# A change to a kernel

A Trainium2 kernel in raw Bass. Each change is traced through the code before it is run; then its result is given, and at the end why.

## The inputs

From the reference program:

~~~python
kernel_name = 'mk_adj_resnorm_d4_adj_r2_a13b54'
~~~

The reference program's inputs, by name, type and shape:

~~~text
x: float32 [4096, 128]
adj: float32 [4096, 4096]
L0_gnn_t: float32 [1]
L0_gnn_alpha: float32 [1]
L0_gnn_W: float32 [128, 128]
L0_gnn_b: float32 [128]
L1_gnn_W_msg: float32 [128, 128]
L1_gnn_b_msg: float32 [128]
L1_gnn_W_ih: float32 [384, 128]
L1_gnn_W_hh: float32 [384, 128]
L1_gnn_b_ih: float32 [384]
L1_gnn_b_hh: float32 [384]
L2_gnn_weight: float32 [128, 128]
L2_gnn_att_src: float32 [1, 4, 32]
L2_gnn_att_dst: float32 [1, 4, 32]
L2_gnn_bias: float32 [128]
L3_gnn_W: float32 [128, 128]
L3_gnn_B: float32 [128]
L3_gnn_mu: float32 [1]
L3_gnn_sigma: float32 [1]
~~~

## The kernel

This version passes the check below. Parts that the changes do not touch are left out, as marked.

~~~python
import concourse.bass as bass
from concourse import mybir
from contextlib import ExitStack
P = 128
N = 4096
F = 128
NT = N // P
CH = 512
NCH = N // CH
TPC = CH // P
TPB = 4
NBLK = NT // TPB
BW = TPB * CH
RING = 4
HEADS = 4
FO = F // HEADS
NTAU = 4
KEPT = NBLK // 2
EPS = 1e-5
CUTOFF = 0.5
TINY = 2.0 ** -60
W0T, WMT, WIT, WHT, W2T, W2N, W3N, WEND = 0, 128, 256, 640, 1024, 1152, 1280, 1408
C_BM, C_BI, C_BH, C_AD, C_AS, C_DG, CEND = 0, 1, 4, 7, 8, 9, 41
R_B0, R_B2, R_B3, R_AL, R_MU, R_SG, REND = 0, 128, 256, 384, 385, 386, 387
LN_EXP = "natural_log_exp_and_others"
HEAD_ORDER = (3, 2, 1, 0)
MASKED = 3
HALF = 2
ODD = NT // 2
PER_L0, PER_L1, PER_L2, PER_L3 = 23, 21, 17, 18
def half_masked(nt):
    return nt % 2 == 1
def masked_squares(nt):
    return sum(1 + half_masked(i) for i in range(nt + 1))
class Order:
    def __init__(self, eng, sem):
        self.eng, self.sem, self.base, self.k = eng, sem, 0, 0
    def step(self, ins):
        ins.then_inc(self.sem, 1)
        self.k += 1
    def settle(self):
        self.eng.wait_ge(self.sem, self.base + self.k)
    def enter(self, c, first, per):
        self.start, self.per = self.base + self.k, per
        self.base, self.k = self.start + (c - first) * per, 0
    def leave(self, iterations):
        assert self.k == self.per, (self.k, self.per)
        self.base, self.k = self.start + iterations * self.per, 0
def gnn_layers_kernel(nc, adjT, adj, x_nat, x_T, wpack, cpack, rpack, out):
    fp32 = mybir.dt.float32
    ALU = mybir.AluOpType
    ACT = mybir.ActivationFunctionType
    ctx = ExitStack()
    with ctx:
        def sb(name, shape):
            return ctx.enter_context(nc.sbuf_tensor(name, shape, fp32))
        def sem(name):
            return ctx.enter_context(nc.semaphore(name))
        xa = sb("xa", [P, N])
        xb = sb("xb", [P, N])
        xt = sb("xt", [P, N])
        gat = sb("gat", [P, N])
        ring = sb("ring", [P, RING, TPB, CH])
        work = sb("work", [P, 2 * NTAU * HEADS * CH])
        tau = work[:, 0:NTAU * HEADS * CH].rearrange("p (b h q) -> p b h q", b=NTAU, h=HEADS)
        tau2 = work[:, NTAU * HEADS * CH:].rearrange("p (b h q) -> p b h q", b=NTAU, h=HEADS)
        rowacc = work[:, 0:BW]
        inv = work[:, :].rearrange("p (s w) -> p s w", s=NBLK)
        kr = work[:, 0:KEPT * BW].rearrange("p (s w) -> p s w", s=KEPT)
        ky = work[:, KEPT * BW:].rearrange("p (s w) -> p s w", s=KEPT)
        s_dram = nc.dram_tensor("s_kept", (NCH * KEPT, P, BW), fp32).ap()
# ... lines 72 to 123 left out
        ps = ctx.enter_context(nc.psum_tensor("ps", [P, 8, CH], fp32))
        bank = [ps[:, i, :] for i in range(8)]
        def tiles(ap):
            return ap.rearrange("p (t f) -> p t f", t=TPC)
        def by_head(ap):
            return ap.rearrange("p (a f) -> p a f", f=FO)
        def chunk(c):
            return bass.ds(c * CH, CH)
        def sum_bank(c):
            return ps[:, bass.ds(c, 1), :].rearrange("p a q -> p (a q)")
        s_wp, s_cp, s_rp, s_xt, s_xt_rest = (sem("in_" + n) for n in ("weights", "columns", "rows", "xT", "xT_rest"))
        x_parts = (0, N // 8, N // 4, N // 2, N)
        s_xa = [sem(f"in_x_{i}") for i in range(RING)]
        blk_in = [sem(f"block_in_{s}") for s in range(RING)]
        s_ident, s_ones, s_bc_ps, s_bc, s_att, s_wd_ps, s_wd, s_consts, s_dt, s_dy0, s_dy1, s_dsig, s_sdg = (
            sem(n) for n in ("ident", "ones", "rows_spread", "rows_kept", "att_masked", "wd_product", "wd_kept",
                             "consts", "diag_cut", "diag_seed", "diag_inverse", "diag_s", "diag_kept"))
        dve_order, act_order = sem("dve_order"), sem("act_order")
        l0_mult, l0_sum, l0_fold, l0_acc_taken, l0_mixed, l0_deg, l0_proj, l0_var, l0_seed, l0_norm, l0_tr, \
            l0_xt_kept, l0_x_kept = (sem("l0_" + n) for n in (
                "block_multiplied", "block_summed", "rows_folded", "acc_taken", "mixed", "degree", "projected",
                "variance", "rstd_seed", "normed", "transposed", "xT_kept", "x_kept"))
        kp_cut, kp_seed, kp_inv, kp_s = (sem("kept_" + n) for n in ("cut", "seed", "inverse", "s"))
        kp_out = [sem(f"kept_stored_{j}") for j in range(KEPT)]
        kp_in = [sem(f"kept_loaded_{j}") for j in range(KEPT)]
        l1_mult, l1_acc_taken, l1_msg_ps, l1_msg, l1_rz, l1_n_ps, l1_gates, l1_npre, l1_n, l1_pre, l1_pre_tr, l1_var, \
            l1_seed, l1_norm, l1_tr, l1_xt, l1_xt_kept, l1_x_kept, l1_g_ps, l1_exps, l1_g = (
                sem("l1_" + n) for n in (
                    "block_multiplied", "acc_taken", "message_product", "message", "rz_products", "n_products", "gates",
                    "n_argument", "n", "residual", "residual_transposed", "variance", "rstd_seed", "normed",
                    "transposed", "xT_staged", "xT_kept", "x_kept", "g_products", "exps", "g_kept"))
        l2_d, l2_vnext, l2_v, l2_tau, l2_sq_g, l2_low, l2_mult, l2_acc_taken, l2_tail_tr, l2_var, l2_seed, l2_rstd, \
            l2_norm, l2_tr, l2_xt, l2_x_kept, l2_h_ps, l2_h = (sem("l2_" + n) for n in (
                "d_spread", "v_next", "v_live", "tau", "squared_pool", "low_complete", "tile_multiplied",
                "acc_taken", "tail_transposed", "variance", "rstd_seed", "rstd", "normed", "transposed",
                "xT_staged", "x_kept", "h_product", "h_kept"))
        l2_den_taken, l2_low_taken, l2_consts, l2_a_sq, l2_c_sq, l2_den_tr, l2_rden = (
            sem("l2_" + n) for n in ("denominators_taken", "low_taken", "constants", "a_squared", "c_squared",
                                     "denominators_transposed", "denominators_inverted"))
        s_sel = sem("selections")
        l3_diag, l3_rest_in = sem("l3_diagonal_part"), sem("l3_rest")
        l3_cut, l3_seed, l3_inv, l3_s, l3_mult, l3_acc_taken, l3_tr, l3_var, l3_rseed, l3_norm, l3_stored = (
            sem("l3_" + n) for n in ("cut", "seed", "inverse", "s", "block_multiplied", "acc_taken", "transposed",
                                     "variance", "rstd_seed", "normed", "stored"))
        def block_loaded(eng, layer, c, b):
            eng.wait_ge(blk_in[b % RING], 16 * (NBLK // RING * (layer * NCH + c) + b // RING + 1))
        block = ctx.enter_context(nc.Block())
        @block.sync
        def _(sp):
            def load(src, c, b):
                sp.dma_start(ring[:, b % RING, :, :].rearrange("p t q -> p (t q)"),
                             src[bass.ds(c * NBLK + b, 1)].rearrange("a p w -> (a p) w")).then_inc(blk_in[b % RING], 16)
            for b in range(RING):
                q = slice(x_parts[b], x_parts[b + 1])
                sp.dma_start(xa[:, q], x_nat[:, q]).then_inc(s_xa[b], 16)
                load(adjT, 0, b)
            sp.dma_start(rp[:, :], rpack).then_inc(s_rp, 16)
            sp.dma_start(cp[:, :], cpack).then_inc(s_cp, 16)
            sp.dma_start(wp[:, :], wpack).then_inc(s_wp, 16)
            def layer0(c, b):
                sp.wait_ge(l0_mult, c * NBLK + (b - RING + 1))
                sp.wait_ge(l0_sum, c * NBLK + (b - RING + 1))
                load(adjT, c, b)
            for b in range(RING, NBLK):
                layer0(0, b)
                if b == RING + 1:
                    sp.dma_start(xt[:, 0:2 * CH], x_T[:, 0:2 * CH]).then_inc(s_xt, 16)
            with sp.Fori(1, NCH) as c:
                for b in range(NBLK):
                    layer0(c, b)
            for b in range(RING):
                sp.wait_ge(l0_mult, NCH * NBLK - RING + b + 1)
                sp.wait_ge(l0_sum, NCH * NBLK - RING + b + 1)
                load(adjT, 0, b)
            def layer1(c, b):
                if b % 2:
                    sp.wait_ge(kp_cut, c * NBLK + (b - RING + 1))
                sp.wait_ge(l1_mult, c * NBLK + (b - RING + 1))
                load(adjT, c, b)
# ... lines 203 to 212 left out
            def layer2(c, b):
                sp.wait_ge(l2_mult, c * NT + (b - RING + 1) * TPB)
                load(adj, c, b)
            for b in range(RING, NBLK):
# ... lines 217 to 220 left out
            def load_r(c, j):
                sp.dma_start(ring[:, j, :, :].rearrange("p t q -> p (t q)"),
                             adjT[bass.ds(c * NBLK + 2 * j, 1)].rearrange("a p w -> (a p) w")).then_inc(blk_in[j], 16)
            def load_s(c, b):
                sp.dma_start(inv[:, b, :], s_dram[bass.ds(c * KEPT + b // 2, 1)].rearrange("a p w -> (a p) w"))\
                    .then_inc(kp_in[b // 2], 16)
            for j in range(RING):
                sp.wait_ge(l2_mult, NCH * NT - (RING - 1 - j) * TPB)
                load_r(0, j)
            for j in range(KEPT):
                sp.wait_ge(kp_out[j], 16 * NCH)
            sp.wait_ge(l2_mult, NCH * NT)
            for b in range(1, NBLK, 2):
                load_s(0, b)
            def layer3(c):
                for b in range(NBLK):
                    if b % 2 == 0:
                        sp.wait_ge(l3_inv, c * KEPT + (b // 2 + 1))
                        load_r(c + 1, b // 2)
                    else:
                        sp.wait_ge(l3_mult, c * NBLK + (b + 1))
                        load_s(c + 1, b)
            def store(c):
                sp.wait_ge(l3_norm, c + 1)
                sp.dma_start(out[:, chunk(c)], stage[:, :]).then_inc(l3_stored, 16)
# ... lines 246 to 253 left out
        def _(pool):
# ... lines 255 to 269 left out
            def square(c, first=False):
                for nt in range(NT):
                    k = 2 if half_masked(nt) else 3
                    pool.wait_ge(l2_tau, (c * NT + (nt + 1)) * HEADS)
                    if not (first and nt < NTAU):
                        pool.wait_ge(l2_mult, c * NT + (nt - NTAU + 1))
                    a = ring[:, nt // TPB % RING, nt % TPB, :]
                    nc.gpsimd.tensor_tensor(tau2[:, nt % NTAU, 0:k, :], tau[:, nt % NTAU, 0:k, :],
                                            a.unsqueeze(1).broadcast_to([P, k, CH]), ALU.mult).then_inc(l2_sq_g, 1)
            for j in range(KEPT):
                pool.wait_ge(kp_out[j], 16 * NCH)
# ... lines 281 to 283 left out
            def l3_rest(c, first=False):
                if not first:
                    pool.wait_ge(l3_var, c)
                at = sdg[:, bass.ds(c * TPC, TPC)].unsqueeze(2).broadcast_to([P, TPC, F])
                nc.gpsimd.tensor_tensor(tiles(t0[:, :]), tiles(xt[:, chunk(c)]), at, ALU.mult).then_inc(l3_diag, 1)
                pool.wait_ge(l3_diag, c + 1)
                nc.gpsimd.tensor_tensor(t1[:, :], t0[:, :], xb[:, chunk(c)], ALU.add).then_inc(l3_rest_in, 1)
# ... lines 291 to 297 left out
        def _(pe):
            mm = nc.tensor.matmul
            def transpose(dst, src_, done):
                for t in range(TPC):
                    last = nc.tensor.transpose(dst[:, t * P:(t + 1) * P], src_[:, t * P:(t + 1) * P], ident[:, :])
                last.then_inc(done, 1)
            def setup():
                pe.wait_ge(s_rp, 16)
                pe.wait_ge(s_ones, 1)
                mm(bank[1][:, 0:REND], ones[0:1, :], rp[0:1, :], start=True, stop=True).then_inc(s_bc_ps, 1)
                pe.wait_ge(s_wp, 16)
                pe.wait_ge(s_att, 1)
                mm(bank[2], wp[:, W2N:W2N + F], attd[:, :, :].rearrange("p h m -> p (h m)"), start=True, stop=True)
                mm(bank[3][:, 0:2 * HEADS], wp[:, W2N:W2N + F], atts[:, :], start=True, stop=True).then_inc(s_wd_ps, 1)
                pe.wait_ge(s_ident, 2)
            def products(layer, x, c, b, done):
                for t in range(TPB):
                    jt = b * TPB + t
                    last = mm(bank[0], x[:, jt * P:(jt + 1) * P], ring[:, b % RING, t, :],
                              start=(jt == 0), stop=(jt == NT - 1))
                last.then_inc(done, 1)
            def l0_degree(c):
                pe.wait_ge(l0_fold, c + 1)
                for t in range(TPC):
                    last = mm(bank[2][:, t:t + 1], rows[:, t * P:(t + 1) * P], ones[:, 0:1], start=True, stop=True)
                last.then_inc(l0_deg, 1)
            def l0_project(c):
                pe.wait_ge(l0_mixed, c + 1)
                for t in range(TPC):
                    last = mm(bank[1][:, t * P:(t + 1) * P], agg2[:, t * P:(t + 1) * P], wp[:, W0T:W0T + F],
                              start=True, stop=True)
                last.then_inc(l0_proj, 1)
            def l0_transpose(c, first):
                if not first:
                    pe.wait_ge(l0_xt_kept, c)
                pe.wait_ge(l0_norm, c + 1)
                transpose(bank[3], stage, l0_tr)
            def l0_chunk(c, tail, first_tail=False):
                for b in range(NBLK):
# ... lines 337 to 339 left out
                    if tail and b == 0:
                        pe.wait_ge(l0_acc_taken, c)
                    if not tail and b < RING:
                        pe.wait_ge(s_xa[b], 16)
                    products(0, xa, c, b, l0_mult)
                    if not tail and b == RING + 1:
                        setup()
                    if tail and b == 0:
# ... lines 348 to 356 left out
            def l2_spread(c, h, to):
                mm(to, wd[:, h, :], xt[:, chunk(c)], start=True, stop=True).then_inc(l2_d, 1)
            def l1_message(c, first):
                if not first:
                    pe.wait_ge(l1_g, c)
                pe.wait_ge(l1_acc_taken, c + 1)
                mm(bank[1], wp[:, WMT:WMT + F], agg[:, :], start=True, stop=True).then_inc(l1_msg_ps, 1)
            def l1_products(c):
                pe.wait_ge(l1_msg, c + 1)
                for g in range(2):
                    mm(bank[2 + g], wp[:, WIT + g * F:WIT + (g + 1) * F], t0[:, :], start=True, stop=False)
                    last = mm(bank[2 + g], wp[:, WHT + g * F:WHT + (g + 1) * F], xt[:, chunk(c)],
                              start=False, stop=True)
                last.then_inc(l1_rz, 1)
                mm(bank[4], wp[:, WIT + 2 * F:WIT + 3 * F], t0[:, :], start=True, stop=True)
                mm(bank[5], wp[:, WHT + 2 * F:WHT + 3 * F], xt[:, chunk(c)], start=True, stop=True)\
                    .then_inc(l1_n_ps, 1)
            def l1_transpose_residual(c):
                pe.wait_ge(l1_pre, c + 1)
                transpose(bank[6], pre, l1_pre_tr)
            def l1_transpose(c):
                pe.wait_ge(l1_norm, c + 1)
                transpose(bank[7], stage, l1_tr)
            def l1_attend(c):
                pe.wait_ge(l1_xt, c + 1)
                for t in range(TPC):
                    last = mm(bank[2][:, t * 2 * HEADS:(t + 1) * 2 * HEADS], stageT[:, t * P:(t + 1) * P], ws[:, :],
                              start=True, stop=True)
                for t in range(TPC):
                    last = mm(bank[1][:, t * P:(t + 1) * P], stageT[:, t * P:(t + 1) * P], wp[:, W2T:W2T + F],
                              start=True, stop=True)
                last.then_inc(l1_g_ps, 1)
# ... lines 389 to 425 left out
            l1_transpose_residual(NCH - 1)
            for h in range(2):
                pe.wait_ge(l2_vnext, h + 1)
                l2_spread(0, 2 + h, bank[4 + h])
            l1_transpose(NCH - 1)
            l1_attend(NCH - 1)
            def l2_tail_low(c):
                pe.wait_ge(l2_acc_taken, c + 1)
                for t in range(TPC):
                    at, q = t * (2 * FO + 2 * HEADS), slice(t * P, (t + 1) * P)
                    mm(bank[6][:, at:at + 2 * FO], low[:, q], sel_n, start=True, stop=True)
                    last = mm(bank[6][:, at + 2 * FO:at + 2 * FO + 2 * HEADS], agg2[:, q], sel_d,
                              start=True, stop=True)
                last.then_inc(l2_den_tr, 1)
            def l2_tail_numerators(c):
                pe.wait_ge(l2_rden, 2 * c + 2)
                transpose(bank[6], agg, l2_tail_tr)
            def l2_transpose(c):
                pe.wait_ge(l2_norm, c + 1)
                transpose(bank[6], stage, l2_tr)
            def l2_project(c):
                pe.wait_ge(l2_xt, c + 1)
                for t in range(TPC):
                    last = mm(bank[6][:, t * P:(t + 1) * P], stageT[:, t * P:(t + 1) * P], wp[:, W3N:W3N + F],
                              start=True, stop=True)
                last.then_inc(l2_h_ps, 1)
            def l2_den(c, nt, tail):
                flags = dict(start=(nt == 0), stop=(nt == NT - 1))
                slot = nt % NTAU
                if tail and nt == 0:
                    pe.wait_ge(l2_den_taken, c)
                pe.wait_ge(l2_tau, (c * NT + (nt + 1)) * HEADS)
                for h in range(HALF):
                    mm(bank[5][h * FO:h * FO + 1, :], en[:, nt, h:h + 1], tau[:, slot, h, :], **flags)
                mm(bank[5][HALF * FO:HALF * FO + 2, :], wd_h[:, nt, :], tau[:, slot, HALF, :], **flags)
                mm(bank[5][MASKED * FO:MASKED * FO + 3, :], wd_m[:, nt, :], tau[:, slot, MASKED, :],
                   start=(nt == 0), stop=False)
            def l2_low_sums(c, nt, tail):
                slot, a = nt % NTAU, ring[:, nt // TPB % RING, nt % TPB, :]
                g_m = gat[:, nt * P + MASKED * FO:nt * P + (MASKED + 1) * FO]
                flags = dict(start=(nt == 0), stop=(nt == NT - 1))
                if tail and nt == 0:
                    pe.wait_ge(l2_low_taken, c)
                pe.wait_ge(l2_c_sq, c * masked_squares(NT - 1) + masked_squares(nt))
                mm(bank[7][0:FO, :], g_m, tau2[:, slot, MASKED, :], **flags)
                if half_masked(nt):
                    pe.wait_ge(l2_a_sq, c * NT + (nt + 1))
                    mm(bank[7][FO:2 * FO, :], g_m, a_sq[slot][:, :], **flags)
                    mm(bank[7][2 * FO:3 * FO, :], neg_h[:, nt // 2 * FO:(nt // 2 + 1) * FO], tau2[:, slot, HALF, :],
                       start=False, stop=(nt == NT - 1))
                else:
                    pe.wait_ge(l2_a_sq, c * NT + (nt + 2))
                    mm(bank[7][FO:2 * FO, :], g_m, a_sq[slot][:, :], **flags)
                    after = nt + 1
                    mm(bank[7][2 * FO:3 * FO, :], gat[:, after * P + HALF * FO:after * P + (HALF + 1) * FO],
                       a_sq[after % NTAU][:, :], start=(nt == 0), stop=False)
                last = mm(bank[5][MASKED * FO:MASKED * FO + 3, :], wd_a[:, nt, :], a, start=False, stop=(nt == NT - 1))
                if nt == NT - 1:
                    last.then_inc(l2_low, 1)
            def l2_num(c, nt, tail):
                flags = dict(start=(nt == 0), stop=(nt == NT - 1))
                slot = nt % NTAU
                if tail and nt == 0:
                    pe.wait_ge(l2_acc_taken, c)
                pe.wait_ge(l2_sq_g, c * NT + (nt + 1))
                for h in range(HEADS):
                    if h == MASKED:
                        g = wg[:, nt * FO:(nt + 1) * FO]
                    elif h == HALF and half_masked(nt):
                        g = wg_h[:, nt // 2 * FO:(nt // 2 + 1) * FO]
                    else:
                        g = gat[:, nt * P + h * FO:nt * P + (h + 1) * FO]
                    last = mm(bank[4][h * FO:(h + 1) * FO, :], g, tau2[:, slot, h, :], **flags)
                last.then_inc(l2_mult, 1)
            def l2_chunk(c, tail, prepare):
                for nt in range(NT):
                    l2_den(c, nt, tail)
                    l2_low_sums(c, nt, tail)
                    l2_num(c, nt, tail)
                    if tail and nt == 2:
                        l2_tail_low(c - 1)
                    if tail and nt == 6:
                        l2_tail_numerators(c - 1)
                    if tail and nt == 16:
                        l2_transpose(c - 1)
                    if tail and nt == 18:
                        l2_project(c - 1)
                    if prepare and nt in (21, 23, 25, 27):
                        if tail and nt == 21:
                            pe.wait_ge(l2_h, c)
                        pe.wait_ge(l2_vnext, (c + 1) * HEADS + (nt - 21) // 2)
                        l2_spread(c + 1, (nt - 21) // 2, bank[6])
            pe.wait_ge(l1_xt_kept, NCH)
            pe.wait_ge(l2_consts, 1)
            pe.wait_ge(s_sel, 1)
            l2_chunk(0, tail=False, prepare=True)
            for c in range(1, NCH - 1):
                l2_chunk(c, tail=True, prepare=True)
            l2_chunk(NCH - 1, tail=True, prepare=False)
            l2_tail_low(NCH - 1)
            l2_tail_numerators(NCH - 1)
            l2_transpose(NCH - 1)
            l2_project(NCH - 1)
            def l3_transpose(c):
                pe.wait_ge(l3_acc_taken, c + 1)
                transpose(bank[0], agg, l3_tr)
            def l3_chunk(c, tail):
                for b in range(NBLK):
                    if b % 2:
                        pe.wait_ge(kp_in[b // 2], 16 * (c + 1))
                    else:
                        pe.wait_ge(l3_s, c * KEPT + (b // 2 + 1))
                    for t in range(TPB):
                        jt = b * TPB + t
                        last = mm(sum_bank(c), xt[:, jt * P:(jt + 1) * P], inv[:, b, t * CH:(t + 1) * CH],
                                  start=(jt == 0), stop=(jt == NT - 1))
                    last.then_inc(l3_mult, 1)
                    if tail and b == 1:
                        l3_transpose(c - 1)
            pe.wait_ge(l2_h, NCH)
            l3_chunk(0, tail=False)
            with pe.Fori(1, NCH) as c:
                l3_chunk(c, tail=True)
            l3_transpose(NCH - 1)
        @block.scalar
        def _(act):
            o = Order(act, act_order)
            fn = nc.scalar.activation
            act.preload_act_table_set(LN_EXP)
            act.wait_ge(s_bc_ps, 1)
            fn(bc[:, :], bank[1][:, 0:REND], ACT.Copy).then_inc(s_bc, 1)
            act.wait_ge(s_wd_ps, 1)
            fn(wd[:, :, :].rearrange("p h m -> p (h m)"), bank[2], ACT.Copy).then_inc(s_wd, 1)
            fn(ws[:, :], bank[3][:, 0:2 * HEADS], ACT.Copy).then_inc(s_wd, 1)
            act.dma_start(xt[:, 2 * CH:], x_T[:, 2 * CH:]).then_inc(s_xt_rest, 16)
            act.wait_ge(s_consts, 1)
# ... lines 562 to 569 left out
            def rstd_seed(c, var, seed):
                act.wait_ge(var, c + 1)
                o.step(fn(lg[:, :], ve[:, :], ACT.Ln))
                o.settle()
                fn(y0[:, :], lg[:, :], ACT.Exp, scale=-0.5).then_inc(seed, 1)
            def l0_take(c, first=False):
                act.wait_ge(l0_mult, (c + 1) * NBLK)
                if not first:
                    act.wait_ge(l0_mixed, c)
                fn(agg[:, :], bank[0], ACT.Copy, scale=bc[:, R_AL:R_AL + 1]).then_inc(l0_acc_taken, 1)
            def l0_keep_xt(c):
                act.wait_ge(l0_tr, c + 1)
                fn(xt[:, chunk(c)], bank[3], ACT.Copy).then_inc(l0_xt_kept, 1)
# ... lines 583 to 591 left out
            def kept_seed(c, j, fresh=False):
                act.wait_ge(kp_cut, c * NBLK + 2 * (j + 1))
                if not fresh:
                    act.wait_ge(kp_out[j], c * 16)
                o.step(fn(ky[:, j, :], kr[:, j, :], ACT.Ln, bias=tinyc))
                o.settle()
                fn(ky[:, j, :], ky[:, j, :], ACT.Exp, scale=-1.0).then_inc(kp_seed, 1)
            def kept_square(c, j):
                act.wait_ge(kp_inv, c * KEPT + (j + 1))
                o.step(fn(ky[:, j, :], ky[:, j, :], ACT.Square, bias=rmu))
            def kept_exp(c, j):
                o.settle()
                fn(ky[:, j, :], ky[:, j, :], ACT.Exp, scale=nk).then_inc(kp_s, 1)
            def kept_sense(c, j):
                kept_square(c, j)
                kept_exp(c, j)
            def kept_store(c, j):
                act.wait_ge(kp_s, c * KEPT + (j + 1))
                act.dma_start(s_dram[bass.ds(c * KEPT + j, 1)].rearrange("a p w -> (a p) w"), ky[:, j, :])\
                    .then_inc(kp_out[j], 16)
            def l2_exp(c, h, source, first=False):
                act.wait_ge(l2_d, c * HEADS + (h + 1))
                if h == 0 and not first:
                    act.wait_ge(l2_v, c * HEADS)
                fn(vnext[:, h, :], source, ACT.Exp, scale=0.8).then_inc(l2_vnext, 1)
            def l1_relu(c):
                act.wait_ge(l1_msg_ps, c + 1)
                fn(t0[:, :], bank[1], ACT.Relu, bias=cp[:, C_BM:C_BM + 1]).then_inc(l1_msg, 1)
            def l1_gate(c):
                act.wait_ge(l1_rz, c + 1)
                fn(t1[:, :], bank[2], ACT.Sigmoid, bias=br).then_inc(l1_gates, 1)
                fn(t2[:, :], bank[3], ACT.Sigmoid, bias=bz).then_inc(l1_gates, 1)
            def l1_candidate(c):
                act.wait_ge(l1_npre, c + 1)
                fn(t3[:, :], agg2[:, :], ACT.Tanh, bias=cp[:, C_BI + 2:C_BI + 3]).then_inc(l1_n, 1)
                act.preload_act_table_set(LN_EXP)
            def l1_stage_xt(c, first=False):
                act.wait_ge(l1_tr, c + 1)
                if not first:
                    act.wait_ge(l1_xt_kept, c)
                fn(stageT[:, :], bank[7], ACT.Copy).then_inc(l1_xt, 1)
            def l1_exp(c):
                act.wait_ge(l1_g_ps, c + 1)
                at = bass.ds(c * TPC, TPC)
                both = bank[2][:, 0:2 * TPC * HEADS].rearrange("p (t k) -> p t k", t=TPC)
                fn(en[:, at, :], both[:, :, 0:HEADS], ACT.Exp).then_inc(l1_exps, 1)
                fn(wn[:, at, :], both[:, :, 0:HEADS], ACT.Exp, scale=-0.8).then_inc(l1_exps, 1)
                fn(vm[:, at, :], both[:, :, HEADS:], ACT.Exp, scale=0.8).then_inc(l1_exps, 1)
            def l1_chunk(c, first_tail=False):
                act.wait_ge(l1_mult, c * NBLK)
                fn(agg[:, :], bank[0], ACT.Copy).then_inc(l1_acc_taken, 1)
                if not first_tail:
                    l1_exp(c - 2)
                kept_sense(c - 1, 2)
# ... lines 646 to 670 left out
            kept_sense(0, 1)
            kept_seed(0, 3, fresh=True)
            kept_store(0, 1)
            l1_chunk(1, first_tail=True)
            with act.Fori(2, NCH) as c:
                o.enter(c, 2, 2 * KEPT + 1)
                l1_chunk(c)
            o.leave(NCH - 2)
            act.wait_ge(l1_mult, NCH * NBLK)
            fn(agg[:, :], bank[0], ACT.Copy).then_inc(l1_acc_taken, 1)
            l1_exp(NCH - 2)
            l1_relu(NCH - 1)
            kept_sense(NCH - 1, 2)
            kept_store(NCH - 1, 2)
            l1_gate(NCH - 1)
            l1_candidate(NCH - 1)
            for h in range(2):
                l2_exp(0, h, bank[4 + h], first=True)
            for h in range(2):
                l2_exp(0, 2 + h, bank[4 + h], first=True)
            rstd_seed(NCH - 1, l1_var, l1_seed)
            kept_sense(NCH - 1, 3)
            kept_store(NCH - 1, 3)
            l1_stage_xt(NCH - 1)
            l1_exp(NCH - 1)
            def l2_live(c, first=False):
                for i, h in enumerate(HEAD_ORDER):
                    if not first:
                        act.wait_ge(l2_tau, (c * NT - 1) * HEADS + (i + 1))
                    if i == 0:
                        act.wait_ge(l2_vnext, (c + 1) * HEADS)
                    fn(bank[h], vnext[:, h, :], ACT.Copy).then_inc(l2_v, 1)
            def l2_take(c):
                act.wait_ge(l2_low, c + 1)
                fn(agg2[:, :], bank[5], ACT.Copy).then_inc(l2_den_taken, 1)
                fn(low[:, :], bank[7], ACT.Copy).then_inc(l2_low_taken, 1)
                act.wait_ge(l2_mult, (c + 1) * NT)
                fn(agg[:, :], bank[4], ACT.Copy).then_inc(l2_acc_taken, 1)
            def l2_normalise(c):
                act.wait_ge(l2_rstd, c + 1)
                for t in range(TPC):
                    last = fn(stage[:, t * P:(t + 1) * P], pre[:, t * P:(t + 1) * P], ACT.Identity,
                              scale=rs[:, t:t + 1], bias=nm[:, t:t + 1])
                last.then_inc(l2_norm, 1)
            def l2_keep_x(c):
                act.wait_ge(l2_norm, c + 1)
                fn(xb[:, chunk(c)], stage[:, :], ACT.Copy).then_inc(l2_x_kept, 1)
            def l2_keep_xt(c):
                act.wait_ge(l2_tr, c + 1)
                fn(stageT[:, :], bank[6], ACT.Copy).then_inc(l2_xt, 1)
            def l2_square_a(c, nt, first):
                if nt % TPB == 0:
                    block_loaded(act, 2, c, nt // TPB)
                if not (first and nt < NTAU):
                    act.wait_ge(l2_mult, c * NT + (nt - NTAU + 1))
                fn(a_sq[nt % NTAU][:, :], ring[:, nt // TPB % RING, nt % TPB, :], ACT.Square).then_inc(l2_a_sq, 1)
            def l2_square_masked(c, nt):
                slot = nt % NTAU
                act.wait_ge(l2_tau, (c * NT + nt) * HEADS + 1)
                fn(tau2[:, slot, MASKED, :], tau[:, slot, MASKED, :], ACT.Square).then_inc(l2_c_sq, 1)
                if half_masked(nt):
                    act.wait_ge(l2_tau, (c * NT + nt) * HEADS + 2)
                    fn(tau2[:, slot, HALF, :], tau[:, slot, HALF, :], ACT.Square).then_inc(l2_c_sq, 1)
            def l2_chunk(c, tail, prepare, first=False):
                l2_square_a(c, 0, first)
                for nt in range(NT):
                    if prepare and nt == NT - 1:
                        l2_live(c + 1)
                    l2_square_masked(c, nt)
                    if tail and nt == 0:
                        l2_take(c - 1)
                    if nt < NT - 1:
                        l2_square_a(c, nt + 1, first)
                    if tail and nt == 12:
                        rstd_seed(c - 1, l2_var, l2_seed)
                    if tail and nt == 15:
                        l2_normalise(c - 1)
                    if tail and nt == 16:
                        l2_keep_x(c - 1)
                    if tail and nt == 17:
                        l2_keep_xt(c - 1)
                    if prepare and nt in (23, 25, 27, 29):
                        l2_exp(c + 1, (nt - 23) // 2, bank[6])
            act.wait_ge(l1_g, NCH)
            l2_live(0, first=True)
            for j in range(KEPT):
                act.wait_ge(kp_out[j], 16 * NCH)
            l2_chunk(0, tail=False, prepare=True, first=True)
            with act.Fori(1, NCH - 1) as c:
                o.enter(c, 1, 1)
                l2_chunk(c, tail=True, prepare=True)
            o.leave(NCH - 2)
            l2_chunk(NCH - 1, tail=True, prepare=False)
            def seed(c, b, fresh=False):
                y = inv[:, b % NBLK, :]
                act.wait_ge(l3_cut, c * KEPT + (b // 2 + 1))
                if not fresh:
                    act.wait_ge(l3_mult, c * NBLK + (b - NBLK + 1))
                o.step(fn(y, ring[:, b // 2 % RING, :, :].rearrange("p t q -> p (t q)"), ACT.Ln, bias=tinyc))
                o.settle()
                fn(y, y, ACT.Exp, scale=-1.0).then_inc(l3_seed, 1)
            def sense(c, b):
                y = inv[:, b % NBLK, :]
                act.wait_ge(l3_inv, c * KEPT + (b // 2 + 1))
                o.step(fn(y, y, ACT.Square, bias=rmu))
                o.settle()
                fn(y, y, ACT.Exp, scale=nk).then_inc(l3_s, 1)
            def l3_take(c, first=False):
                act.wait_ge(l3_mult, (c + 1) * NBLK)
                fn(agg[:, :], sum_bank(c), ACT.Copy).then_inc(l3_acc_taken, 1)
            def l3_chunk(c, tail, begin=0, first=False, last=False):
                for b in range(begin, NBLK, 2):
                    if not (last and b == NBLK - 2):
                        seed(c, b + 2, fresh=first and b + 2 < NBLK)
                    sense(c, b)
                    if tail and b == 0:
                        l3_take(c - 1)
                    if tail and b == 4:
                        rstd_seed(c - 1, l3_var, l3_rseed)
            l2_take(NCH - 1)
            seed(0, 0, fresh=True)
            seed(0, 2, fresh=True)
            sense(0, 0)
            rstd_seed(NCH - 1, l2_var, l2_seed)
            l2_normalise(NCH - 1)
            l2_keep_x(NCH - 1)
            l2_keep_xt(NCH - 1)
            l3_chunk(0, tail=False, begin=2, first=True)
            with act.Fori(1, NCH - 1) as c:
                o.enter(c, 1, 2 * KEPT + 1)
                l3_chunk(c, tail=True)
            o.leave(NCH - 2)
            l3_chunk(NCH - 1, tail=True, last=True)
            l3_take(NCH - 1)
            rstd_seed(NCH - 1, l3_var, l3_rseed)
        @block.vector
        def _(dve):
            o = Order(dve, dve_order)
            v = nc.vector
            def step(ins):
                o.step(ins)
            def then(ins):
                o.step(ins)
                o.settle()
            def setup():
                then(v.memset(attd[:, :, :], 0.0))
                step(v.memset(atts[:, :], 0.0))
                then(v.memset(tinyc, TINY))
                dve.wait_ge(s_cp, 16)
                dve.wait_ge(s_ones, 1)
                for h in range(HEADS):
                    q = slice(h * FO, (h + 1) * FO)
                    step(v.tensor_scalar(attd[q, h, :], ones[q, :], cp[q, C_AD:C_AD + 1], None, ALU.mult))
                    step(v.tensor_copy(atts[q, h:h + 1], cp[q, C_AS:C_AS + 1]))
                    step(v.tensor_copy(atts[q, HEADS + h:HEADS + h + 1], cp[q, C_AD:C_AD + 1]))
                o.settle()
                step(v.tensor_tensor(br, cp[:, C_BI:C_BI + 1], cp[:, C_BH:C_BH + 1], ALU.add))
# ... lines 828 to 844 left out
            def variance(src, done):
                for t in range(TPC):
                    step(v.bn_stats(st[:, t, :], src[:, t * P:(t + 1) * P]))
                o.settle()
                me, qe, mo, qo = (st[:, :, i] for i in (1, 2, 4, 5))
                dif, dif2, q = (mv[:, i, :] for i in (1, 2, 3))
                step(v.tensor_tensor(msum, me, mo, ALU.add))
                step(v.tensor_tensor(q, qe, qo, ALU.add))
                then(v.tensor_tensor(dif, me, mo, ALU.subtract))
                step(v.tensor_scalar(q, q, 1.0 / F, EPS, ALU.mult, ALU.add))
                then(v.scalar_tensor_tensor(out=dif2, in0=dif, scalar=0.25, in1=dif, op0=ALU.mult, op1=ALU.mult))
                v.tensor_tensor(ve[:, :], q, dif2, ALU.add).then_inc(done, 1)
            def rstd(seeded, c, done=None):
# ... lines 858 to 865 left out
                if done is None:
                    then(ins)
                else:
                    ins.then_inc(done, 1)
            def normalise(src, done):
                for t in range(TPC):
                    last = v.tensor_scalar(stage[:, t * P:(t + 1) * P], src[:, t * P:(t + 1) * P],
                                           rs[:, t:t + 1], nm[:, t:t + 1], ALU.mult, ALU.add)
                last.then_inc(done, 1)
            def l0_mix(c):
                dve.wait_ge(l0_acc_taken, c + 1)
                v.scalar_tensor_tensor(out=agg2[:, :], in0=xt[:, chunk(c)], scalar=oma, in1=agg[:, :],
                                       op0=ALU.mult, op1=ALU.add).then_inc(l0_mixed, 1)
# ... lines 879 to 894 left out
            def l0_finish(c, first=False):
                rstd(l0_seed, c)
                if not first:
                    dve.wait_ge(l0_x_kept, c)
                    dve.wait_ge(l0_tr, c)
                normalise(pre, l0_norm)
            def l0_chunk(c, tail, first_tail=False):
                for b in range(NBLK):
                    block_loaded(dve, 0, c, b)
                    src = ring[:, b % RING, :, :].rearrange("p t q -> p (t q)")
                    if b == 0:
                        if tail:
                            dve.wait_ge(l0_fold, c)
                        v.tensor_copy(rowacc, src).then_inc(l0_sum, 1)
                    else:
                        dve.wait_ge(l0_sum, c * NBLK + b)
                        v.tensor_tensor(rowacc, rowacc, src, ALU.add).then_inc(l0_sum, 1)
                    if not tail and b == RING + 1:
                        setup()
                    if tail and b == 0:
# ... lines 915 to 932 left out
            def l1_argument(c):
                dve.wait_ge(l1_gates, 2 * c + 1)
                dve.wait_ge(l1_n_ps, c + 1)
                then(v.scalar_tensor_tensor(out=pre[:, :], in0=bank[5], scalar=cp[:, C_BH + 2:C_BH + 3], in1=t1[:, :],
                                            op0=ALU.add, op1=ALU.mult))
                v.tensor_tensor(agg2[:, :], pre[:, :], bank[4], ALU.add).then_inc(l1_npre, 1)
            def l1_residual(c):
                dve.wait_ge(l1_n, c + 1)
                dve.wait_ge(l1_npre, c + 1)
                then(v.tensor_tensor(pre[:, :], xt[:, chunk(c)], t3[:, :], ALU.subtract))
                then(v.tensor_tensor(pre[:, :], pre[:, :], t2[:, :], ALU.mult))
                then(v.tensor_tensor(pre[:, :], pre[:, :], t3[:, :], ALU.add))
                v.tensor_tensor(pre[:, :], pre[:, :], xt[:, chunk(c)], ALU.add).then_inc(l1_pre, 1)
            def l1_variance(c):
                dve.wait_ge(l1_pre_tr, c + 1)
                variance(bank[6], l1_var)
            def l1_finish(c, first=False):
                rstd(l1_seed, c)
                if not first:
                    dve.wait_ge(l1_x_kept, c)
                    dve.wait_ge(l1_tr, c)
                normalise(bank[6], l1_norm)
            def l1_attend(c):
                dve.wait_ge(l1_exps, 3 * c + 3)
                es = en[:, :, :].rearrange("p t h -> p (t h)")[:, bass.ds(c * TPC * HEADS, TPC * HEADS)]
                v.tensor_tensor(by_head(gat[:, chunk(c)]), by_head(bank[1]),
                                es.unsqueeze(2).broadcast_to([P, TPC * HEADS, FO]), ALU.mult).then_inc(l1_g, 1)
            def kept_cut(c, j, fresh=False):
                block_loaded(dve, 1, c, 2 * j + 1)
                if not fresh:
                    dve.wait_ge(kp_inv, c * KEPT + (j - KEPT + 1))
                a = ring[:, (2 * j + 1) % RING, :, :].rearrange("p t q -> p (t q)")
                v.scalar_tensor_tensor(out=kr[:, j, :], in0=a, scalar=CUTOFF, in1=a, op0=ALU.is_lt,
                                       op1=ALU.mult).then_inc(kp_cut, NBLK // KEPT)
            def kept_refine(c, j):
                dve.wait_ge(kp_seed, c * KEPT + (j + 1))
                then(v.tensor_tensor(kr[:, j, :], kr[:, j, :], ky[:, j, :], ALU.mult))
                v.scalar_tensor_tensor(out=ky[:, j, :], in0=kr[:, j, :], scalar=2.0, in1=ky[:, j, :],
                                       op0=ALU.subtract, op1=ALU.mult).then_inc(kp_inv, 1)
            def l1_chunk(c, kept=True, first_tail=False):
                if kept:
                    kept_cut(c, 0)
                if not first_tail:
                    l1_attend(c - 2)
                kept_refine(c - 1, 3)
# ... lines 978 to 1013 left out
            with dve.Fori(2, NCH) as c:
                o.enter(c, 2, PER_L1)
                l1_chunk(c)
            o.leave(NCH - 2)
            l1_chunk(NCH, kept=False)
            l1_attend(NCH - 1)
            def l2_invert(c):
                dve.wait_ge(l2_den_tr, c + 1)
                sums = bank[6][:, 0:TPC * (2 * FO + 2 * HEADS)].rearrange("p (t k) -> p t k", t=TPC)
                at = vm[:, bass.ds(c * TPC, TPC), :]
                step(v.tensor_tensor(dsum[:, :, :], at, sums[:, :, 2 * FO + HEADS:], ALU.mult))
                v.tensor_tensor(dv[:, :, :].rearrange("p t (h f) -> p t h f", f=FO),
                                sums[:, :, 0:2 * FO].rearrange("p t (h f) -> p t h f", f=FO),
                                at[:, :, HALF:].unsqueeze(3).broadcast_to([P, TPC, 2, FO]), ALU.mult)\
                    .then_inc(l2_rden, 1)
                o.settle()
                then(v.tensor_tensor(dsum[:, :, :], dsum[:, :, :], sums[:, :, 2 * FO:2 * FO + HEADS], ALU.add))
                v.reciprocal(rden[:, :], dsum[:, :, :].rearrange("p t h -> p (t h)")).then_inc(l2_rden, 1)
            def l2_combine(c):
                dve.wait_ge(l2_tail_tr, c + 1)
                dve.wait_ge(l2_rden, 2 * c + 2)
                masked = tiles(bank[6])[:, :, HALF * FO:]
                then(v.tensor_tensor(masked, masked, dv[:, :, :], ALU.add))
                then(v.tensor_tensor(by_head(bank[6]), by_head(bank[6]),
                                     rden[:, :].unsqueeze(2).broadcast_to([P, TPC * HEADS, FO]), ALU.mult))
                then(v.tensor_tensor(pre[:, :], bank[6], xa[:, chunk(c)], ALU.add))
                variance(pre, l2_var)
            def l2_keep_h(c):
                dve.wait_ge(l2_h_ps, c + 1)
                v.tensor_tensor(tiles(xt[:, chunk(c)]), tiles(bank[6]),
                                bc[:, R_B3:R_B3 + F].unsqueeze(1).broadcast_to([P, TPC, F]), ALU.add)\
                    .then_inc(l2_h, 1)
            def l2_chunk(c, tail, first=False):
                for nt in range(NT):
                    if nt % TPB == 0:
                        block_loaded(dve, 2, c, nt // TPB)
                    if not (first and nt < NTAU):
                        dve.wait_ge(l2_mult, c * NT + (nt - NTAU + 1))
                    a = ring[:, nt // TPB % RING, nt % TPB, :]
                    for i, h in enumerate(HEAD_ORDER):
                        if nt == 0:
                            dve.wait_ge(l2_v, c * HEADS + (i + 1))
                        v.scalar_tensor_tensor(out=tau[:, nt % NTAU, h, :], in0=bank[h], scalar=wn[:, nt, h:h + 1],
                                               in1=a, op1=ALU.mult,
                                               op0=ALU.is_lt if h == MASKED or h == HALF and half_masked(nt)
                                               else ALU.max).then_inc(l2_tau, 1)
                    if tail and nt == 6:
                        l2_invert(c - 1)
                    if tail and nt == 11:
                        l2_combine(c - 1)
                    if tail and nt == 14:
                        rstd(l2_seed, c - 1, l2_rstd)
                    if tail and nt == 20:
                        l2_keep_h(c - 1)
            def l2_weights():
                heads = gat[:, :].rearrange("p (t f) -> p t f", f=P)
                odd = heads[:, 1:NT:2, HALF * FO:(HALF + 1) * FO]
                e_m, w_m = en[:, :, MASKED:MASKED + 1], wn[:, :, MASKED:MASKED + 1]
                e_h, w_h = en[:, 1:NT:2, HALF:HALF + 1], wn[:, 1:NT:2, HALF:HALF + 1]
                v.memset(wd_h[:, 0:NT:2, 1:2], 0.0).then_inc(l2_consts, 1)
                v.tensor_copy(wd_h[:, 0:NT:2, 0:1], en[:, 0:NT:2, HALF:HALF + 1]).then_inc(l2_consts, 1)
                v.tensor_tensor(wd_h[:, 1:NT:2, 0:1], e_h, w_h, ALU.mult).then_inc(l2_consts, 1)
                v.tensor_scalar(wd_h[:, 1:NT:2, 1:2], e_h, -1.0, None, ALU.mult).then_inc(l2_consts, 1)
                v.tensor_tensor(wd_m[:, :, 0:1], e_m, w_m, ALU.mult).then_inc(l2_consts, 1)
                v.tensor_scalar(wd_m[:, :, 1:2], e_m, -1.0, None, ALU.mult).then_inc(l2_consts, 1)
                v.memset(wd_m[:, :, 2:3], 0.0).then_inc(l2_consts, 1)
                v.memset(wd_a[:, :, 0:1], 0.0).then_inc(l2_consts, 1)
                v.tensor_copy(wd_a[:, :, 1:2], e_m).then_inc(l2_consts, 1)
                v.memset(wd_a[:, 0:NT:2, 2:3], 0.0).then_inc(l2_consts, 1)
                v.tensor_copy(wd_a[:, 1:NT:2, 2:3], e_h).then_inc(l2_consts, 1)
                v.memset(bank[5], 0.0).then_inc(l2_consts, 1)
                v.memset(bank[7], 0.0).then_inc(l2_consts, 1)
                v.tensor_tensor(wg.rearrange("p (t f) -> p t f", f=FO), heads[:, :, MASKED * FO:],
                                     w_m.broadcast_to([P, NT, FO]), ALU.mult).then_inc(l2_consts, 1)
                v.tensor_scalar(neg_h.rearrange("p (t f) -> p t f", f=FO), odd, -1.0, None, ALU.mult).then_inc(l2_consts, 1)
                v.tensor_tensor(wg_h[:, :].rearrange("p (t f) -> p t f", f=FO), odd,
                                     w_h.broadcast_to([P, ODD, FO]), ALU.mult).then_inc(l2_consts, 1)
            dve.wait_ge(l1_g, NCH)
            l2_weights()
# ... lines 1093 to 1099 left out
            def cut(c, j):
                dve.wait_ge(blk_in[j % RING], 16 * (3 * NCH * NBLK // RING + c + j // RING + 1))
                r = ring[:, j % RING, :, :].rearrange("p t q -> p (t q)")
                v.scalar_tensor_tensor(out=r, in0=r, scalar=CUTOFF, in1=r, op0=ALU.is_lt, op1=ALU.mult)\
                    .then_inc(l3_cut, 1)
            def refine(c, j):
                r, y = ring[:, j, :, :].rearrange("p t q -> p (t q)"), inv[:, 2 * j, :]
                dve.wait_ge(l3_seed, c * KEPT + (j + 1))
                then(v.tensor_tensor(r, r, y, ALU.mult))
                v.scalar_tensor_tensor(out=y, in0=r, scalar=2.0, in1=y, op0=ALU.subtract, op1=ALU.mult)\
                    .then_inc(l3_inv, 1)
            def l3_residual(c, first=False):
                dve.wait_ge(l3_tr, c + 1)
                dve.wait_ge(l3_rest_in, c + 1)
                if not first:
                    dve.wait_ge(l3_norm, c)
                then(v.tensor_tensor(pre[:, :], t1[:, :], bank[0], ALU.add))
                variance(pre, l3_var)
            def l3_finish(c, first=False):
                rstd(l3_rseed, c)
                if not first:
                    dve.wait_ge(l3_stored, 16 * c)
                normalise(pre, l3_norm)
            def l3_chunk(c, tail, begin=0, first_tail=False, last=False):
                for j in range(begin, NBLK - KEPT):
                    refine(c, j)
                    if not (last and j >= NBLK - KEPT - 2):
                        cut(c, j + 2)
                    if tail and j == 2:
                        l3_residual(c - 1, first_tail)
                    if tail and j == 3:
                        l3_finish(c - 1, first_tail)
# ... lines 1132 to 1149 left out
            l3_finish(NCH - 1)
    return nc
_INS = ['adjT', 'adj', 'x_nat', 'x_T', 'wpack', 'cpack', 'rpack']
def kernel(**inputs):
# ... lines 1154 to 1176 left out
    for name in _INS:
        v = _np.ascontiguousarray(arrays[name])
        dram[f"in_{name}_dram"] = v
        args.append(nc.dram_tensor(f"in_{name}_dram", v.shape, _mybir.dt.from_np(v.dtype), kind="ExternalInput").ap())
    args.append(nc.dram_tensor("out_0_dram", (P, N), _mybir.dt.from_np(_np.dtype('float32')), kind="ExternalOutput").ap())
    gnn_layers_kernel(nc, *args)
    r = _run(nc, [dram], core_ids=[0])
    return r.results[0]["out_0_dram"].reshape(P, NT, F).transpose(1, 0, 2).reshape(N, F)
~~~

## The check

Each version is built for the chip and then run in the instruction-level simulator with its race detector on. The run must end, and the outputs must be finite and agree with the reference within bounds. A version can fail by a data race, a semaphore race, a deadlock, NaN or inf, wrong values, a read of memory that it has not written, or a refusal by the build. The simulator fills memory that was never written with NaN and refuses most reads of bytes that still belong to an earlier tile.

## Change 1, to the kernel above

~~~diff
--- before.py
+++ after.py
@@ -32,6 +32,8 @@
     return nt % 2 == 1
 def masked_squares(nt):
     return sum(1 + half_masked(i) for i in range(nt + 1))
+def squares_before(nt):
+    return masked_squares(nt - 1) if nt > 0 else -sum(1 + half_masked(i) for i in range(nt, 0))
 class Order:
     def __init__(self, eng, sem):
         self.eng, self.sem, self.base, self.k = eng, sem, 0, 0
@@ -157,8 +159,8 @@
                 "d_spread", "v_next", "v_live", "tau", "squared_pool", "low_complete", "tile_multiplied",
                 "acc_taken", "tail_transposed", "variance", "rstd_seed", "rstd", "normed", "transposed",
                 "xT_staged", "x_kept", "h_product", "h_kept"))
-        l2_den_taken, l2_low_taken, l2_consts, l2_a_sq, l2_c_sq, l2_den_tr, l2_rden = (
-            sem("l2_" + n) for n in ("denominators_taken", "low_taken", "constants", "a_squared", "c_squared",
+        l2_den_read, l2_den_taken, l2_low_taken, l2_consts, l2_a_sq, l2_c_sq, l2_den_tr, l2_rden = (
+            sem("l2_" + n) for n in ("denominators_read", "denominators_taken", "low_taken", "constants", "a_squared", "c_squared",
                                      "denominators_transposed", "denominators_inverted"))
         s_sel = sem("selections")
         l3_diag, l3_rest_in = sem("l3_diagonal_part"), sem("l3_rest")
@@ -459,7 +461,7 @@
                     mm(bank[5][h * FO:h * FO + 1, :], en[:, nt, h:h + 1], tau[:, slot, h, :], **flags)
                 mm(bank[5][HALF * FO:HALF * FO + 2, :], wd_h[:, nt, :], tau[:, slot, HALF, :], **flags)
                 mm(bank[5][MASKED * FO:MASKED * FO + 3, :], wd_m[:, nt, :], tau[:, slot, MASKED, :],
-                   start=(nt == 0), stop=False)
+                   start=(nt == 0), stop=False).then_inc(l2_den_read, 1)
             def l2_low_sums(c, nt, tail):
                 slot, a = nt % NTAU, ring[:, nt // TPB % RING, nt % TPB, :]
                 g_m = gat[:, nt * P + MASKED * FO:nt * P + (MASKED + 1) * FO]
@@ -501,7 +503,10 @@
                 for nt in range(NT):
                     l2_den(c, nt, tail)
                     l2_low_sums(c, nt, tail)
-                    l2_num(c, nt, tail)
+                    if nt > 0:
+                        l2_num(c, nt - 1, tail)
+                    elif tail:
+                        l2_num(c - 1, NT - 1, tail)
                     if tail and nt == 2:
                         l2_tail_low(c - 1)
                     if tail and nt == 6:
@@ -522,6 +527,7 @@
             for c in range(1, NCH - 1):
                 l2_chunk(c, tail=True, prepare=True)
             l2_chunk(NCH - 1, tail=True, prepare=False)
+            l2_num(NCH - 1, NT - 1, True)
             l2_tail_low(NCH - 1)
             l2_tail_numerators(NCH - 1)
             l2_transpose(NCH - 1)
@@ -1047,12 +1053,16 @@
                 for nt in range(NT):
                     if nt % TPB == 0:
                         block_loaded(dve, 2, c, nt // TPB)
-                    if not (first and nt < NTAU):
-                        dve.wait_ge(l2_mult, c * NT + (nt - NTAU + 1))
+                    free = not (first and nt < NTAU)
+                    if free:
+                        dve.wait_ge(l2_den_read, c * NT + (nt - NTAU + 1))
+                        dve.wait_ge(l2_c_sq, c * masked_squares(NT - 1) + squares_before(nt - NTAU + 1))
                     a = ring[:, nt // TPB % RING, nt % TPB, :]
                     for i, h in enumerate(HEAD_ORDER):
                         if nt == 0:
                             dve.wait_ge(l2_v, c * HEADS + (i + 1))
+                        if free and i == 1:
+                            dve.wait_ge(l2_sq_g, c * NT + (nt - NTAU + 1))
                         v.scalar_tensor_tensor(out=tau[:, nt % NTAU, h, :], in0=bank[h], scalar=wn[:, nt, h:h + 1],
                                                in1=a, op1=ALU.mult,
                                                op0=ALU.is_lt if h == MASKED or h == HALF and half_masked(nt)
~~~

### Trace

1. The diff, in order.
   - `squares_before(nt)`: new Python helper for semaphore counts, no memory.
   - `l2_den_read`: one new semaphore in the unpacked tuple, names and strings in the same order.
   - `l2_den`: the last denominator matmul on `bank[5]` now increments `l2_den_read`.
   - PE `l2_chunk`: `l2_num` (bank[4], `tau2`, `l2_mult`) moves one tile later, across the chunk boundary too.
   - PE epilogue: `l2_num(NCH - 1, NT - 1, True)` before the last tail.
   - DVE `l2_chunk`: the `l2_mult` wait before writing `tau` is replaced by waits on `l2_den_read`, `l2_c_sq` and, from the second head on, `l2_sq_g`.

2. Helper values. `masked_squares(NT - 1)` is 16·1 + 16·2 = 48. For nt=4 the argument is 1, giving `masked_squares(0)` = 1, which is tile 0's single square. For nt=3 the argument is 0, giving 0, so the wait is 48c, all of the previous chunk. For nt=0 the argument is -3: Python gives -3%2=1, -2%2=0, -1%2=1, so the sum is 2+1+2 = 5 and the wait is 48c-5. Tiles 29, 30, 31 have 2, 1, 2 squares, so that count means tile 28 is finished. The counts are exact.

3. Does DVE overwrite a `tau` slot that is still being read? The readers of tile nt-4 are PE `l2_den`, Pool `square` (heads 0..k-1, k 2 or 3) and ACT `l2_square_masked` (head 3, and head 2 on odd tiles). `l2_den_read` at c*32+nt-3 covers PE, because the Trainium skill's TensorE page states that matmuls complete in program order, so the last head's increment covers all four. `l2_c_sq` covers ACT. `HEAD_ORDER` begins with head 3, which Pool never reads; the `l2_sq_g` wait at i == 1 precedes heads 2, 1, 0. All readers are ordered.

4. Is `tau2` still safe, now that `l2_tau` no longer implies `l2_mult`? Pool waits `l2_mult` at nt-3 itself. ACT's `l2_square_masked(c, nt)` waits only on `l2_tau`, but `l2_square_a(c, nt)` stands before it in ACT's program with `act.wait_ge(l2_mult, c * NT + (nt - NTAU + 1))`. For nt=4, c=0 it needs 1, which is `l2_num` of tile 0. That matmul follows `l2_low_sums` of tile 0 on PE, so both readers of slot 0 are done. Tiles nt and nt-4 share parity, so each head of `tau2` keeps its writer. No conflict remains here.

5. Are ring blocks reloaded too early? SP's layer 2 load of block 4 waits `l2_mult` 4. `l2_num(3)` requires Pool's square of tile 3 and stands behind `l2_low_sums(3)`, which waited on ACT's square of tile 3 (`l2_a_sq` 4) and reads `a` itself. DVE's reads precede the tau increments that `l2_den(3)` waited on. The later position of `l2_num` only delays the load.

6. Can chunk 0 progress with the delay? Take nt=4. PE runs `l2_den(4)`, then `l2_low_sums(4)`, even, needing `l2_a_sq` 6, which is `l2_square_a(0, 5)`. That needs `l2_mult` 2, from `l2_num(1)`, issued at trip 2. DVE's tile 4 needs `l2_den_read` 1, `l2_c_sq` 1, `l2_sq_g` 1, all available. Middle trip nt=16: `l2_low_sums(16)` needs `l2_square_a(17)`, which needs `l2_mult` 14 from `l2_num(13)`, issued at trip 14. Last trip nt=31: `l2_square_a(31)` needs 28, from `l2_num(27)`, issued at trip 28. ACT's `l2_live(1)` at nt=31 needs tau of tile 31, which needs only the squares of tile 27. Chunk 0 runs to `l2_low_sums(0, 31)` and `l2_num(0, 30)`, leaving `l2_mult` at 31.

7. What happens at the boundary, c=1, nt=0? PE order is now:
   - `l2_den(1, 0, tail)`: waits `l2_den_taken` 1 and `l2_tau` 132.
   - `l2_low_sums(1, 0, tail)`: waits `l2_low_taken` 1, `l2_c_sq` 49, and, since tile 0 is even, `pe.wait_ge(l2_a_sq, c * NT + (nt + 2))` = 34.
   - only then `l2_num(0, 31, tail)`, the 32nd increment of `l2_mult`.

   ACT order in the same chunk is:
   - `l2_square_a(1, 0)`: waits `l2_mult` 29, met; `l2_a_sq` becomes 33.
   - `l2_square_masked(1, 0)`: `l2_tau` 129, met by DVE.
   - `l2_take(0)`: waits `l2_low` 1, copies bank[5] and bank[7], incrementing `l2_den_taken` and `l2_low_taken`; then `act.wait_ge(l2_mult, (c + 1) * NT)` with c=0, which is 32.
   - only then `l2_square_a(1, 1)`, the 34th increment of `l2_a_sq`.

8. Does anything else supply either count? `l2_mult` is incremented only in `l2_num`, and 32 calls are needed; 31 have been issued. `l2_a_sq` is incremented only in `l2_square_a`; the count is 33. The `if tail and nt == 0: l2_take(c - 1)` line precedes `if nt < NT - 1: l2_square_a(...)` in ACT's body. Waits hold each engine's instruction stream in program order, so neither engine can pass. PE waits for ACT's 34, ACT waits for PE's 32. The cycle has no timing in it. In the earlier order, `l2_num(0, 31)` stood before `l2_den(1, 0)`, so `l2_mult` reached 32 without needing anything from the next chunk.

9. Remaining places. `l2_num(c - 1, NT - 1, tail)` has nt=31, so its `l2_acc_taken` wait does not fire and its `start` flag is False, correct for bank[4]. The next start in bank[4], `l2_num(1, 0)` at trip 1, waits `l2_acc_taken` 1. `l2_tail_low(0)` at nt=2 is after it. The matmul operands are unchanged, so no new legality question arises. `wg_h`, `neg_h` and the other weights are written before DVE's first tau, whose count PE awaits, so moving `l2_num` later cannot expose them. Lines left out in `l0_chunk`, `l1_chunk`, `rstd` and `setup` do not hold either side of the cycle: both engines' layer 2 bodies are printed there.

10. Weighing. The slot-reuse waits, the riskiest looking part, are exact and leave no race in chunk 0. The shifted numerator matmul meets the accumulator copy in `l2_take` at the first chunk boundary, and the circular wait of step 7 follows on every schedule. It is met before any output is written. The forecast is that PE and ACT stop at the start of layer 2's second chunk, with `l2_mult` at 31 and `l2_a_sq` at 33, and the run ends as a deadlock.

Verdict before the run: it deadlocks (chance of passing: 3 in 100).

### Result

The version deadlocked.

~~~text
DeadlockException: Deadlock detected!
simulate(): machine quiescent with 42 timeline(s) still parked — deadlock:
  core 0 I-1901: parked on SemWait { wait: SyncWait { sync_type: semaphore, id: 196, ant_name: Some("l2_a_squared"), wait_mode: sem_ge_imm, wait_value: Some(34), wait_reg: None }, receive_overhead_ns: 29 }
  core 0 I-6431: parked on SemWait { wait: SyncWait { sync_type: semaphore, id: 180, ant_name: Some("l2_tile_multiplied"), wait_mode: sem_ge_reg, wait_value: None, wait_reg: Some("Activation_tmp_6415") }, receive_overhead_ns: 8 }
[cut]
~~~

## Trying a fix

Steps 7 and 8 found this: I-1901, parked on `l2_a_squared` 34, is PE in `l2_low_sums(1, 0)`; I-6431, parked on `l2_tile_multiplied` through an Activation register, is ACT in `l2_take(0)`. The rest is cut. The late `l2_num` must precede those low sums.

~~~diff
--- before.py
+++ after.py
@@ -503,9 +503,9 @@
                 for nt in range(NT):
                     l2_den(c, nt, tail)
+                    if tail and nt == 0:
+                        l2_num(c - 1, NT - 1, tail)
                     l2_low_sums(c, nt, tail)
                     if nt > 0:
                         l2_num(c, nt - 1, tail)
-                    elif tail:
-                        l2_num(c - 1, NT - 1, tail)
                     if tail and nt == 2:
                         l2_tail_low(c - 1)
~~~

After `l2_den(1, 0)`, which needs only `l2_den_taken` 1 and `l2_tau` 132, `l2_num(0, 31)` needs `l2_sq_g` 32; Pool's last square needs `l2_mult` 28. The count reaches 32, ACT leaves `l2_take(0)` and supplies `l2_a_sq` 34. The numerators still trail the next tile's denominators. Slot 3 of `tau2` and `a_sq` stay guarded by `l2_mult`. What remains is a race that the deadlock hid, or a dependence in left-out lines; both look unlikely. Chance of passing: 88 in 100.

The patched version passed the check.

The run confirms that the patched version ends, agrees with the reference and raises no race; it was not run on a chip. The patch cures the fault. At each boundary it gives up the trailing of the numerators behind the next chunk's first low sums; inside a chunk the shift stays. "must precede those low sums" is too strong: deferring ACT's wait for the 32nd `l2_mult` past `l2_square_a(1, 1)` would also break the cycle.

## Why change 1 failed

Each engine's stream stops at an unmet wait, and in the printed code only `l2_num` increments `l2_mult` and only `l2_square_a` increments `l2_a_sq`. Before the change, `l2_num(0, 31)` asked for nothing from chunk 1, so ACT's wait for the full count in its next chunk could not hold that increment up. A chip would hang too; the Trainium skill's page on debugging hangs names unsatisfiable semaphore waits as a cause.

The trace in hindsight. The forecast was right, and by the real cause. Steps 7 and 8 decided it, and the message bears them out. The patched version keeps the new DVE waits and, inside each chunk, the shifted `l2_num`, so its pass agrees in the simulator with steps 2 to 5 on slot reuse and ring reload. Step 6's "needs only the squares of tile 27" is too narrow: DVE's tile 31 also waits for `l2_den_read` 28. That count arrives, so the step's conclusion stands. The cycle rested on no left-out line.

To carry over. When an increment is moved later in one engine's stream, take each wait that needs it and check that nothing behind that wait is needed, directly or through another engine, by the instructions that the increment has moved past.
